# A change to a kernel

A Trainium2 kernel in raw Bass. Each change is traced through the code before it is run; then its result is given, and at the end why.

## The inputs

From the reference program:

~~~python
kernel_name = 'mk_decoder_preln_d2_seqx_r4_7573a1'
~~~

The reference program's inputs, by name, type and shape:

~~~text
x: float32 [32, 128, 256]
ctx_1024: float32 [32, 128, 256]
L0_attn_in_proj_w: float32 [512, 256]
L0_attn_in_proj_b: float32 [512]
L0_attn_conv_w: float32 [256, 1, 4]
L0_attn_conv_b: float32 [256]
L0_attn_bc_w: float32 [32, 256]
L0_attn_bc_b: float32 [32]
L0_attn_dt_w: float32 [256, 256]
L0_attn_dt_b: float32 [256]
L0_attn_A_log: float32 [256, 16]
L0_attn_D: float32 [256]
L0_attn_out_w: float32 [256, 256]
L0_attn_out_b: float32 [256]
L0_attn_ln_g: float32 [256]
L0_attn_ln_b: float32 [256]
L0_xattn_Wq: float32 [256, 256]
L0_xattn_Wk: float32 [256, 256]
L0_xattn_Wv: float32 [256, 256]
L0_ffn_norm1_w: float32 [256]
L0_ffn_norm2_w: float32 [256]
L0_ffn_wq: float32 [256, 256]
L0_ffn_wk: float32 [256, 256]
L0_ffn_wv: float32 [256, 256]
L0_ffn_wo: float32 [256, 256]
L0_ffn_router_w: float32 [256, 8]
L0_ffn_sh_gate: float32 [256, 512]
L0_ffn_sh_up: float32 [256, 512]
L0_ffn_sh_down: float32 [512, 256]
L0_ffn_e_gate: float32 [8, 256, 512]
L0_ffn_e_up: float32 [8, 256, 512]
L0_ffn_e_down: float32 [8, 512, 256]
L1_attn_Wi: float32 [256, 256]
L1_attn_bi: float32 [256]
L1_attn_Wh: float32 [256, 256]
L1_attn_bh: float32 [256]
L1_xattn_Wqkv: float32 [256, 768]
L1_xattn_bqkv: float32 [768]
L1_xattn_Wqkv_aux: float32 [256, 768]
L1_xattn_bqkv_aux: float32 [768]
L1_xattn_Wo: float32 [256, 256]
L1_xattn_bo: float32 [256]
L1_xattn_g: float32 [16]
L1_ffn_gate_w: float32 [8, 256]
L1_ffn_balance_bias: float32 [8]
L1_ffn_w1: float32 [8, 512, 256]
L1_ffn_w2: float32 [8, 256, 512]
~~~

## The kernel

This version passes the check below. Parts that the changes do not touch are left out, as marked.

~~~python
import numpy as np
import concourse.bass as bass
from concourse import mybir
from contextlib import ExitStack
F32 = mybir.dt.float32
BF16 = mybir.dt.bfloat16
U32 = mybir.dt.uint32
I32 = mybir.dt.int32
ALU = mybir.AluOpType
ACT = mybir.ActivationFunctionType
AX = mybir.AxisListType
def after(eng, sem, count):
    if not isinstance(count, int) or count > 0:
        eng.wait_ge(sem, count)
def weave(main, side):
    due = next(side, None)
    for step in main:
# ... lines 18 to 22 left out
    for _ in side:
# ... lines 24 to 26 left out
    while any(h is not None for h in heads):
# ... lines 28 to 30 left out
class Chain:
    def __init__(self, eng, sem, per, turn):
        self.eng, self.sem, self.per, self.turn, self.k = eng, sem, per, turn, 0
    def __call__(self, step):
        self.k += 1
        assert self.k <= self.per
        step.then_inc(self.sem, 1)
        self.eng.wait_ge(self.sem, self.turn * self.per + self.k)
    def turn_over(self):
        assert self.k == self.per, (self.k, self.per)
class Stage:
    def __init__(self, nc, numbers):
        self.nc, self.stack, self.numbers, self.left = nc, ExitStack(), numbers, iter(numbers)
    def take(self, name, shape, dtype=F32):
        return self.stack.enter_context(self.nc.sbuf_tensor(name, shape, dtype))
    def sem(self, name):
        return self.stack.enter_context(self.nc.semaphore(name, num=next(self.left)))
    def end(self):
        self.stack.close()
def flat(a):
    return a.rearrange("p a b -> p (a b)")
EPS, TINY = 1e-5, 1e-30
D, L, KD, NS = 256, 128, 2, 16
# ... lines 54 to 59 stand in the diff
    return a.rearrange("p (h d) -> p h d", h=NH)
def seqs(a):
    return a.rearrange("p (s t) -> p s t", s=GS)
def decoder_kernel(nc, ins, out):
    NG = ins["x"].shape[0] // GS
    ctx = ExitStack()
    def sem(name):
        return ctx.enter_context(nc.semaphore(name))
    def keep(name, shape, dtype=F32):
        return ctx.enter_context(nc.sbuf_tensor(name, shape, dtype))
    X = keep("X", [128, NG, GS, D])
    ident = keep("ident", [128, 128])
    neg_half, eps = keep("neg_half", [128, 16]), keep("eps", [128, 16])
    rms_eps, minus_one = keep("rms_eps", [128, 16]), keep("minus_one", [128, 16])
# ... lines 74 to 80 stand in the diff
    mamba_mem = Stage(nc, sem_set[0])
    m_w_sb = mamba_mem.take("m_w", [128, 2240])
    w_in = m_w_sb[:, 0:1024].rearrange("p (k o) -> p k o", k=KD)
    w_dt = m_w_sb[:, 1024:1536].rearrange("p (k o) -> p k o", k=KD)
# ... lines 85 to 96 left out
    xn = mamba_mem.take("xn", [128, 2, GS, D])
# ... lines 98 to 145 left out
    NU = KD * NS
# ... lines 147 to 173 left out
        link = Chain(dve, m_vec, 1, g)
# ... lines 175 to 190 left out
    def mamba_early_scalar(act, g, p):
# ... lines 192 to 194 left out
        for s in range(GS):
            step = nc.scalar.activation(xn[:, p, s], X[:, g, s], ACT.Identity, bias=rst[:, 0, 3, s:s + 1],
                                        scale=rst[:, 0, 1, s:s + 1])
# ... lines 198 to 224 left out
        link = Chain(dve, m_vec3, 7, g)
# ... lines 226 to 253 left out
        link(nc.vector.scalar_tensor_tensor(out=gate[:, p], in0=flat(gate_tanh), scalar=1.0, in1=flat(half_gate),
                                            op0=ALU.add, op1=ALU.mult))
# ... lines 256 to 406 left out
        link = Chain(dve, m_vec2, 1, g)
# ... lines 408 to 448 left out
        link = Chain(pool, m_pool2, 4, g)
# ... lines 450 to 479 left out
    def attention(tag, turn, sets, relu=False, rms=None, out_w=None):
        A = len(sets)
        UNITS = GS * A * KD
        mem = Stage(nc, sem_set[turn])
# ... lines 484 to 502 left out
        share = t("share", [128, A, NH])
        xn = t("xn", [128, 2, GS, D])
        hn = t("hn", [128, GS, D]) if rms else None
        xT = t("xT", [128, KD, GT])
# ... lines 507 to 525 left out
        loaded, ready, ctx_in, ones_set = s("loaded"), s("ready"), [s("ctx_in0"), s("ctx_in1")], s("ones_set")
        mean, scaled_by, normed, vec, pool_c = s("mean"), s("scaled_by"), s("normed"), s("vec"), s("pool_c")
        full, empty = s("full"), s("empty")
        scored, shifted, maxed, exped, turned, taken, valued, rowed, recip, parted, back_in, x_done = map(s, (
            "scored", "shifted", "maxed", "exped", "turned", "taken", "valued", "rowed", "recip", "parted",
            "back_in", "x_done"))
# ... lines 532 to 661 left out
        def front_tensor(pe, g, p):
            for j, part in enumerate(front_parts):
# ... lines 664 to 672 left out
                elif part[0] in "qk":
                    a, c = (0, part[1]) if part[0] == "q" else part[1:]
                    src = xT if part[0] == "q" or sets[a] == "x" else cT[:, p]
                    wt = halves["wq" if part[0] == "q" else f"wk{a}"]
# ... lines 677 to 680 left out
                else:
                    a, h = part[1:]
                    src = xT if sets[a] == "x" else cT[:, p]
# ... lines 684 to 697 left out
        def unit(i):
            k, rest = divmod(i, A * KD)
            return (k, *divmod(rest, KD))
        def units_tensor(pe, g, p):
            def scores(i):
                k, a, jp = unit(i)
# ... lines 704 to 718 left out
            def values(i):
                k, a, jp = unit(i)
# ... lines 721 to 740 left out
        def units_vector(dve, g, p):
            def rows(i):
# ... lines 743 to 754 left out
                dst = heads(ctx_rows[:, p, k])
# ... lines 756 to 782 left out
            def take(i):
                u = UNITS * g + i
                after(act, turned, u + 1)
                after(act, valued, u - 1)
                nc.scalar.activation(pT[:, i % 2].rearrange("p h q -> p (h q)"), flat(PS[:, 4:6]), ACT.Copy).then_inc(taken, 1)
# ... lines 788 to 868 left out
        def run(eng, front, units, back):
            def turn(g, p):
                sides = []
                if not isinstance(g, int) or g > 0:
                    sides.append(back(eng, g - 1, 1 - p))
                if not isinstance(g, int) or g + 1 < NG:
                    sides.append(front(eng, g + 1, 1 - p))
                weave(units(eng, g, p), merged(*sides))
            alone(front(eng, 0, 0))
            turn(0, 0)
            with eng.Fori(0, (NG - 2) // 2) as pair:
                turn(2 * pair + 1, 1)
                turn(2 * pair + 2, 0)
            turn(NG - 1, 1)
            alone(back(eng, NG - 1, 1))
# ... lines 884 to 886 left out
        def sync(sp):
            setup_load(sp)
            if cT is not None:
                load_ctx(sp, 0, 0)
                load_ctx(sp, 1, 1)
                with sp.Fori(0, (NG - 2) // 2) as pair:
                    load_ctx(sp, 2 * pair + 2, 0)
                    load_ctx(sp, 2 * pair + 3, 1)
        def tensor(pe):
            pe.wait_ge(loaded, 16 * n_loads)
# ... lines 897 to 900 left out
        def vector(dve):
            setup_vector(dve)
            run(dve, front_vector, units_vector, back_vector if out_w else none)
        def pool(pl):
# ... lines 905 to 917 stand in the diff
            with eng.Fori(0, NG // 2) as pair:
                for p in range(2):
                    body(2 * pair + p, p, pair)
        def vector(dve):
            def take(g, p, pair):
                dve.wait_ge(turned, g + 1)
                for c in range(KD):
                    if scale is None:
                        step = nc.vector.tensor_copy(dst_g[:, c, g], TB(p)[:, c])
                    else:
                        step = nc.vector.tensor_tensor(dst_g[:, c, g], TB(p)[:, c], scale[:, c:c + 1].broadcast_to([128, GT]), ALU.mult)
                step.then_inc(taken, 1)
            def stats(g, p, pair):
                for k in range(GS):
                    step = nc.vector.bn_stats(st[:, p, k], src[:, g, k])
                step.then_inc(vec, 1)
                dve.wait_ge(vec, g + 1)
# ... lines 935 to 937 left out
                step.then_inc(mean, 1)
            def body(g, p, pair):
                if norm:
                    stats(g, p, pair)
                take(g, p, pair)
# ... lines 943 to 950 left out
            stats(NG - 1, 1, None)
            take(NG - 2, 0, None)
            take(NG - 1, 1, None)
# ... lines 954 to 967 stand in the diff
                for k in range(GS):
                    if norm:
                        step = nc.scalar.activation(xn[:, g, k], src[:, g, k], ACT.Identity, bias=rs[:, g, 3, k:k + 1],
                                                    scale=rs[:, g, 1, k:k + 1])
                    else:
                        step = nc.scalar.activation(xn[:, g, k], src[:, g, k], ACT.Copy)
                step.then_inc(normed, 1)
            first(0)
            first(1)
            with act.Fori(0, NG // 2 - 1) as pair:
                for p in range(2):
                    g = 2 * pair + p + 2
# ... lines 980 to 985 stand in the diff
                        if norm:
                            step = nc.scalar.activation(xn[:, p, k], src[:, g, k], ACT.Identity, bias=rs[:, p, 3, k:k + 1],
                                                        scale=rs[:, p, 1, k:k + 1])
                        else:
                            step = nc.scalar.activation(xn[:, p, k], src[:, g, k], ACT.Copy)
                    step.then_inc(normed, 1)
        spare_s = t("spare_s", [128, 1])
        def tensor(pe):
            def turn(g, p):
                pe.wait_ge(normed, g + 1)
# ... lines 996 to 999 left out
                step.then_inc(turned, 1)
            turn(0, 0)
            turn(1, 1)
# ... lines 1003 to 1009 stand in the diff
        TURNS = L // (2 * WIN)
        mem = Stage(nc, sem_set[turn])
        t = lambda name, shape: mem.take(f"{tag}_{name}", shape)
        s = lambda name: mem.sem(f"{tag}_{name}")
# ... lines 1014 to 1016 left out
        xT = t("xT", [128, KD, B * L])
        ring = t("ring", [128, KD, B, 2 * WIN])
        HS = t("HS", [128, KD, B, L])
        loaded, bias_set, pre, copied, summed, turned, added = map(
            s, ("loaded", "bias_set", "pre", "copied", "summed", "turned", "added"))
        tanhed, ready = [s("tanhed0"), s("tanhed1")], [s("ready0"), s("ready1")]
        rows = feature_rows(tag + "f", mem, X, xT, norm=True)
        xT_g = xT.rearrange("p k (g r) -> p k g r", r=GT)
# ... lines 1025 to 1027 left out
        def sync(sp):
            for dst, name in ((wi, "wi"), (wh, "wh"), (bs, "b")):
                sp.dma_start(dst[:], ins[f"{tag}_{name}"]).then_inc(loaded, 16)
# ... lines 1031 to 1087 left out
        def vector(dve):
# ... lines 1089 to 1105 left out
            with dve.Fori(0, TURNS) as turn:
                for place in range(2):
                    for m in range(KD):
                        dve.wait_ge(tanhed[m], (2 * turn + place + 1) * WIN + 1)
                    nc.vector.tensor_copy(HS_w[:, :, 2 * turn + place],
                                          ring.rearrange("p k b j -> p (k b) j")[:, :, place * WIN:place * WIN + WIN]).then_inc(copied, 1)
            x_seq = X.rearrange("p g s d -> p (g s) d")
            for b in range(0, B, 2):
                dve.wait_ge(turned, b // 2 + 1)
                nc.vector.tensor_tensor(x_seq[:, b:b + 2], x_seq[:, b:b + 2],
                                        PS[:, b // 2 % 2].rearrange("p (b d) -> p b d", b=2), ALU.add).then_inc(added, 1)
            dve.wait_ge(added, B // 2)
        def pool(pl):
# ... lines 1119 to 1174 stand in the diff
            with pe.Fori(0, NG // 2) as pair:
                for p in range(2):
                    g = 2 * pair + p
                    pe.wait_ge(logit_in, g + 1)
                    for k in range(KD):
                        step = nc.tensor.matmul(PS[0:E, p], wr_k[:, k], xT_g[:, k, g], start=k == 0, stop=k == KD - 1)
                    step.then_inc(logit, 1)
            pe.wait_ge(logit_in, NG + 2)
# ... lines 1183 to 1194 stand in the diff
            dve.wait_ge(back, 1)
            if gated:
                link(V.tensor_reduce(top[:, 0], from_p, AX.X, ALU.max))
                link(V.tensor_tensor(lg[:], from_p, by_e(top[:, 0]), ALU.subtract))
                dve.sem_inc(routed, 1)
                dve.wait_ge(exped, 1)
                link(V.tensor_reduce(top[:, 1], lg[:], AX.X, ALU.add))
                link(V.reciprocal(top[:, 1], top[:, 1]))
                link(V.tensor_tensor(lg[:], lg[:], by_e(top[:, 1]), ALU.mult))
            else:
                link(V.tensor_tensor(lg[:], from_p, vec[:].unsqueeze(1).broadcast_to([128, TILES, E]), ALU.add))
                dve.sem_inc(routed, 1)
# ... lines 1207 to 1213 stand in the diff
                link(V.tensor_tensor(tmp[:], tmp[:], rank, ALU.mult))
                link(V.tensor_reduce(top[:, 4], tmp[:], AX.X, ALU.max))
# ... lines 1216 to 1221 stand in the diff
                dve.wait_ge(exped, 2)
                link(V.tensor_scalar(top[:, 0], top[:, 4], 1.0, None, ALU.add))
                link(V.reciprocal(top[:, 0], top[:, 0]))
                link(V.tensor_tensor(top[:, 1], top[:, 4], top[:, 0], ALU.mult))
            else:
                link(V.tensor_tensor(top[:, 4], top[:, 2], top[:, 3], ALU.add))
            if not gated:
                link(V.tensor_scalar(top[:, 4], top[:, 4], 1e-6, None, ALU.add))
                link(V.reciprocal(top[:, 4], top[:, 4]))
# ... lines 1231 to 1339 stand in the diff
        eng.wait_ge(passed[n], 5)
        after(eng, cleared, n)
        eng.drain()
    block = ctx.enter_context(nc.Block())
    @block.sync
    def _(sp):
        sp.dma_start(ident[:], ins["ident"]).then_inc(setup, 16)
        for t, name in ((m_w_sb, "m_w"), (m_v_sb, "m_v"), (b_bc, "m_bbc"), (m_rows, "m_rows"), (selector, "m_sel")):
            sp.dma_start(t[:], ins[name]).then_inc(m_loaded, 16)
        for g in range(NG):
            sp.dma_start(X[:, g], ins["x"][g * GS:g * GS + GS].rearrange("s t d -> t s d")).then_inc(x_first[g] if g < 2 else x_rest, 16)
        for n, st in enumerate(stages):
            sp.sem_inc(passed[n], 1)
            sp.wait_ge(passed[n], 5)
# ... lines 1354 to 1359 stand in the diff
            sp.dma_start(out[g * GS:g * GS + GS].rearrange("s t d -> t s d"), X[:, g]).then_inc(stored, 16)
        sp.wait_ge(stored, 16 * NG)
    @block.gpsimd
    def _(pool):
# ... lines 1364 to 1368 left out
        pool.wait_ge(setup, 17)
        mamba(pool, mamba_early_pool, mamba_late_pool, mamba_scan_pool, mamba_back_pool)
        for n, st in enumerate(stages):
# ... lines 1372 to 1377 stand in the diff
    def _(act):
        mamba_setup_scalar(act)
        act.wait_ge(m_half, 1)
# ... lines 1381 to 1388 left out
    def _(dve):
# ... lines 1390 to 1396 left out
    def _(pe):
# ... lines 1398 to 1406 left out
def kernel(**inputs):
# ... lines 1408 to 1412 left out
    def rows_in(w):
        k = w.shape[0] // 128
        return w.reshape(k, 128, w.shape[1]).transpose(1, 0, 2).reshape(128, -1)
    def per_row(v):
        return v.reshape(v.shape[0] // 128, 128, -1).transpose(1, 0, 2).reshape(128, -1)
    def to_all(v):
        return np.broadcast_to(v.reshape(1, -1), (128, v.size))
# ... lines 1420 to 1437 left out
    groups = seqs_n // GS
# ... lines 1439 to 1450 left out
    _, wka, wva = np.split(e["Wqkv_aux"], 3, axis=1)
    bq, bk, bv = np.split(e["bqkv"], 3)
    _, bka, bva = np.split(e["bqkv_aux"], 3)
    arrays |= {
        "e_wq": rows_in(wq), "e_wk0": rows_in(wk), "e_wv0": rows_in(wv), "e_wk1": rows_in(wka), "e_wv1": rows_in(wva),
        "e_wo": rows_in(e["Wo"]), "e_bq": per_row(bq), "e_bk0": per_row(bk), "e_bk1": per_row(bka),
        "e_bv0": to_all(bv), "e_bv1": to_all(bva), "e_bo": to_all(e["bo"]), "e_gate": to_all(e["g"]), "e_mask": strip_mask,
    }
    r = {k[8:]: v for k, v in a.items() if k.startswith("L1_attn_")}
# ... lines 1460 to 1479 stand in the diff
    out = nc.dram_tensor("out_0", a["x"].shape, F32, kind="ExternalOutput").ap()
    decoder_kernel(nc, ins, out)
    r = run(nc, [fed], core_ids=[0])
    return r.results[0]["out_0"]
~~~

## The check

Each version is built for the chip and then run in the instruction-level simulator with its race detector on. The run must end, and the outputs must be finite and agree with the reference within bounds. A version can fail by a data race, a semaphore race, a deadlock, NaN or inf, wrong values, a read of memory that it has not written, or a refusal by the build. The simulator fills memory that was never written with NaN and refuses most reads of bytes that still belong to an earlier tile. The race detector takes semaphore waits and drains, with what follows from them, as order. Queue order serves between TensorE's matmuls and transposes, except in the row-tile case below; on another engine it does not order a compute instruction's write after an earlier compute instruction's read, whatever the distance. It also counts as data races, when nothing orders them, two engines on one PSUM bank and 32-partition quadrant, reads included; two matmuls from different row tiles of one tiling mode into one bank and quadrant; and two Pool instructions in which different Q7 cores both read or both write the same 16 partitions, the cores being counted from each operand's start partition. A wait on an engine's compute instruction covers its earlier compute instructions. Most reads of SBUF or PSUM bytes last written under another tensor's name are refused, padding included.

## Change 1, to the kernel above

~~~diff
--- before.py
+++ after.py
@@ -54,6 +54,8 @@
 GS = 4
 GT = GS * L
 STAGES, SET = 7, 60
+def units_of_list(groups):
+    return 2 * groups + 7
 NH, DH = 16, 16
 RMS_EPS = 1e-6
 def heads(a):
@@ -74,7 +76,10 @@
     PS = ctx.enter_context(nc.psum_tensor("PS", [128, 8, 512], F32))
     x_first, x_rest = [sem("x_first0"), sem("x_first1")], sem("x_rest")
     setup, stored = sem("setup"), sem("stored")
-    cleared = sem("cleared")
+    cleared, zeroed, listed = sem("cleared"), sem("zeroed"), sem("listed")
+    UNITS = units_of_list(NG)
+    rows_by_expert = nc.dram_tensor("rows_by_expert", (UNITS * GT, D), F32, kind="Internal").ap()
+    out_by_expert = nc.dram_tensor("out_by_expert", (UNITS * GT, D), F32, kind="Internal").ap()
     passed = [sem(f"passed{n}") for n in range(STAGES)]
     own = passed[-1].num + 1
     sem_set = [range(own, own + SET), range(own + SET, own + 2 * SET)]
@@ -905,13 +910,14 @@
             run(pl, front_pool, units_pool, back_pool if out_w else none)
         mem.end()
         return dict(x_done=x_done, back_in=back_in, sync=sync, tensor=tensor, scalar=scalar, vector=vector, pool=pool)
-    def feature_rows(tag, mem, src, dst, norm=False, scale=None):
+    def feature_rows(tag, mem, src, dst, norm=False, scale=None, xn=None, keep_rows=None):
         t = lambda name, shape: mem.take(f"{tag}_{name}", shape)
         s = lambda name: mem.sem(f"{tag}_{name}")
-        xn = t("xn", [128, 2, GS, D])
+        xn = t("xn", [128, 2, GS, D]) if xn is None else xn
         st, mvs, rs = t("st", [128, 2, GS, 6]), t("mvs", [128, 2, GS, 2]), t("rs", [128, 2, 4, GS])
         spare = t("spare", [128, 1])
-        vec, mean, chain, scaled_by, normed, turned, taken = map(s, ("vec", "mean", "chain", "scaled_by", "normed", "turned", "taken"))
+        vec, mean, chain, scaled_by, normed, turned, taken, kept = map(s, (
+            "vec", "mean", "chain", "scaled_by", "normed", "turned", "taken", "kept"))
         TB = lambda p: PS[:, 2 * p:2 * p + 2]
         dst_g = dst.rearrange("p k (g r) -> p k g r", r=GT)
         def each(eng, body):
@@ -954,14 +960,25 @@
         def pool(pl):
             if not norm:
                 return
-            def body(g, p, pair):
+            def rstd(g, p):
                 link = Chain(pl, chain, 3, g)
                 pl.wait_ge(mean, g + 1)
                 link(nc.gpsimd.tensor_tensor(rs[:, p, 0], mvs[:, p, :, 1], eps[:, 0:GS], ALU.add))
                 link(nc.gpsimd.tensor_tensor(rs[:, p, 1], rs[:, p, 0], neg_half[:, 0:GS], ALU.pow))
                 link(nc.gpsimd.tensor_tensor(rs[:, p, 2], mvs[:, p, :, 0], rs[:, p, 1], ALU.mult))
                 nc.gpsimd.tensor_tensor(rs[:, p, 3], rs[:, p, 2], minus_one[:, 0:GS], ALU.mult).then_inc(scaled_by, 1)
-            each(pl, body)
+            def keep_group(g, p):
+                if keep_rows is not None:
+                    pl.wait_ge(normed, g + 1)
+                    nc.gpsimd.tensor_copy(keep_rows[:, g], xn[:, p]).then_inc(kept, 1)
+            rstd(0, 0)
+            rstd(1, 1)
+            with pl.Fori(0, NG // 2 - 1) as pair:
+                for p in range(2):
+                    keep_group(2 * pair + p, p)
+                    rstd(2 * pair + p + 2, p)
+            keep_group(NG - 2, 0)
+            keep_group(NG - 1, 1)
         def scalar(act):
             def first(g):
                 act.wait_ge(scaled_by, g + 1) if norm else None
@@ -980,6 +997,8 @@
                     if norm:
                         act.wait_ge(scaled_by, g + 1)
                     act.wait_ge(normed, g)
+                    if keep_rows is not None:
+                        act.wait_ge(kept, g - 1)
                     act.wait_ge(turned, g - 1)
                     nc.scalar.activation(spare_s[:], eps[:, 0:1], ACT.Copy)
                     for k in range(GS):
@@ -1003,7 +1022,7 @@
             with pe.Fori(0, NG // 2 - 1) as pair:
                 for p in range(2):
                     turn(2 * pair + p + 2, p)
-        return dict(vector=vector, pool=pool, scalar=scalar, tensor=tensor, taken=taken)
+        return dict(vector=vector, pool=pool, scalar=scalar, tensor=tensor, taken=taken, kept=kept)
     def recurrence(tag, turn):
         WIN = 8
         B = NG * GS
@@ -1119,56 +1138,70 @@
             rows["pool"](pl)
         mem.end()
         return dict(sync=sync, tensor=tensor, scalar=scalar, vector=vector, pool=pool)
-    def experts(tag, turn, src, gated):
+    def experts(tag, turn, src, gated, rows_by_expert, out_by_expert, listed):
         E = 8
-        SH = 1 if gated else 0
-        N = E + SH
+        SHN = NG if gated else 0
+        UNITS = units_of_list(NG)
         F, FC = 512, 4
         TILES = NG * GS
         mem = Stage(nc, sem_set[turn])
-        t = lambda name, shape: mem.take(f"{tag}_{name}", shape)
+        t = lambda name, shape, dtype=F32: mem.take(f"{tag}_{name}", shape, dtype)
         s = lambda name: mem.sem(f"{tag}_{name}")
-        UPS = KD * F if gated else 0
-        WN = KD * F + UPS + FC * D
+        UPS = (2 if gated else 1) * KD * F
+        WN = UPS + FC * D
         w = t("w", [128, 2, WN])
         w_gate = w[:, :, 0:KD * F].rearrange("p r (k f) -> p r k f", k=KD)
-        w_up = w[:, :, KD * F:2 * KD * F].rearrange("p r (k f) -> p r k f", k=KD)
-        w_down = w[:, :, KD * F + UPS:].rearrange("p r (f d) -> p r f d", f=FC)
+        w_up = w[:, :, UPS - KD * F:UPS].rearrange("p r (k f) -> p r k f", k=KD)
+        w_down = w[:, :, UPS:].rearrange("p r (f d) -> p r f d", f=FC)
         wr = t("wr", [128, KD * E])
         vec = t("v", [128, KD if gated else E])
+        const = t("const", [128, 128 + E + NG + UNITS])
+        before_me = const[:, 0:128]
+        order = const[:, 128:128 + E]
+        whole = const[:, 128 + E:128 + E + NG]
+        unit_no = const[:, 128 + E + NG:]
+        rows_full = src if gated else t("rows_full", [128, NG, GS, D])
         xT = t("xT", [128, KD, NG * GT])
         xT_g = xT.rearrange("p k (g r) -> p k g r", r=GT)
-        lT = t("lT", [E, NG * GT])
+        big = t("big", [128, 2 * GS * 2 * D])
+        lT = big[0:E, 0:NG * GT]
         lT_g = lT.rearrange("e (g r) -> e g r", r=GT)
-        order = t("order", [128, E])
+        ones = t("ones", [128, 128])
         lg = t("lg", [128, TILES, E])
         tmp = t("tmp", [128, TILES, E])
         best = t("best", [128, 2, TILES, E])
-        top = t("top", [128, 6, TILES])
-        share = t("share", [128, NG, GS, N])
-        share_now = t("share_now", [128, GS])
+        chosen, total, until, place, first_of = (t(n, [128, E, TILES]) for n in ("chosen", "total", "until", "place", "first_of"))
+        filled, units_e, last_e, base_e = t("filled", [128, E, NG]), t("units_e", [128, E]), t("last_e", [128, E]), t("base_e", [128, E])
+        ones_e = t("ones_e", [128, E])
+        passed_e, expert_f, expert_i = t("passed_e", [128, UNITS, E]), t("expert_f", [128, UNITS]), t("expert_i", [128, UNITS], I32)
+        top = t("top", [128, 5, TILES])
+        slot_f = t("slot_f", [128, TILES, 2])
+        slot = t("slot", [128, NG, GS, 2], I32)
+        share = t("share", [128, NG, GS, 2])
+        slot_now, share_now = t("slot_now", [128, 2, GS, 2], I32), t("share_now", [128, 2, GS, 2])
+        staged_rows = t("staged_rows", [128, 2, GS, D])
+        unit_rows = t("unit_rows", [128, 2, GS, D])
+        unit_T = t("unit_T", [128, 2, KD, GT])
+        mark = t("mark", [128, 1])
         act_b = t("act_b", [128, 2, GT])
-        hid = t("hid", [128, FC, GT])
-        rows = feature_rows(tag + "f", mem, src, xT, norm=not gated, scale=vec if gated else None)
+        hid = t("hid", [128, 2, FC, GT])
+        y_rows = t("y_rows", [128, 2, GS, D])
+        y_got = big.rearrange("p (r k j d) -> p r k j d", r=2, k=GS, j=2)
+        rows = feature_rows(tag + "f", mem, src, xT, norm=not gated, scale=vec if gated else None,
+                            xn=staged_rows, keep_rows=None if gated else rows_full)
         GB = lambda c: PS[:, 2 * (c % 2)]
         UB = lambda c: PS[:, 2 * (c % 2) + 1]
-        DB = PS[:, 4:8, 0:D]
-        loaded, w_in = s("loaded"), [s("w_in0"), s("w_in1")]
-        logit, logit_in, back, routed, exped, link_s = map(s, ("logit", "logit_in", "back", "routed", "exped", "link"))
-        full, silued, hidden, down, added, shared_now = map(s, ("full", "silued", "hidden", "down", "added", "share_now"))
-        def load(sp, k, p):
-            after(sp, down, FC * NG * (k - 1))
-            sp.dma_start(w[:, p], ins[f"{tag}_w"][k]).then_inc(w_in[p], 16)
-        def sync(sp):
-            for dst, name in ((wr, "wr"), (vec, "v"), (order, "order")):
-                sp.dma_start(dst[:], ins[f"{tag}_{name}"]).then_inc(loaded, 16)
-            load(sp, 0, 0)
-            load(sp, 1, 1)
-            with sp.Fori(0, N // 2 - 1) as pair:
-                load(sp, 2 * pair + 2, 0)
-                load(sp, 2 * pair + 3, 1)
-            if N % 2:
-                load(sp, N - 1, 0)
+        DB = PS[:, 4:6].rearrange("p b (s d) -> p (b s) d", s=2)
+        TB = PS[:, 6:8]
+        list_units = rows_by_expert.rearrange("(u r p) d -> p u r d", p=128, r=GS)
+        out_units = out_by_expert.rearrange("(u r p) d -> p u r d", p=128, r=GS)
+        loaded, w_gu, w_dn = s("loaded"), [s("w_gu0"), s("w_gu1")], [s("w_dn0"), s("w_dn1")]
+        logit, logit_in, back, routed, exped, link_s, chose, ranked, placed = map(s, (
+            "logit", "logit_in", "back", "routed", "exped", "link", "chose", "ranked", "placed"))
+        full, silued, hidden, down, taken, turned, turned_in = map(s, (
+            "full", "silued", "hidden", "down", "taken", "turned", "turned_in"))
+        staged, in_list, row_in, y_out = s("staged"), [s("in_list0"), s("in_list1")], [s("row_in0"), s("row_in1")], [s("y_out0"), s("y_out1")]
+        asked, got, share_set, halved, combined = s("asked"), [s("got0"), s("got1")], s("share_set"), s("halved"), s("combined")
         def router_tensor(pe):
             pe.wait_ge(rows["taken"], NG)
             wr_k = wr.rearrange("p (k e) -> p k e", k=KD)
@@ -1183,12 +1216,21 @@
             for n in range(TILES):
                 step = nc.tensor.transpose(PS[:, 7, n * E:n * E + E], lT[:, n * L:n * L + L], ident[0:E, 0:E])
             step.then_inc(back, 1)
+        def rank_tensor(pe):
+            pe.wait_ge(chose, 1)
+            nc.tensor.matmul(PS[:, 4, 0:E * TILES], before_me, chosen.rearrange("p e n -> p (e n)"), start=True, stop=True)
+            nc.tensor.matmul(PS[:, 5, 0:E * TILES], ones[:], chosen.rearrange("p e n -> p (e n)"), start=True, stop=True).then_inc(ranked, 1)
         def router_vector(dve):
+            nc.vector.memset(ones_e[:], 1.0).then_inc(link_s, 1)
+            nc.vector.memset(first_of[:], 1.0).then_inc(link_s, 1)
+            dve.wait_ge(link_s, 2)
+            nc.vector.memset(first_of[:, :, 0:1], 0.0).then_inc(link_s, 1)
             with dve.Fori(0, NG // 2) as pair:
                 for p in range(2):
                     dve.wait_ge(logit, 2 * pair + p + 1)
                     nc.vector.tensor_copy(lT_g[:, 2 * pair + p], PS[0:E, p]).then_inc(logit_in, 1)
             link = Chain(dve, link_s, 99, 0)
+            link.k = 3
             V = nc.vector
             by_e = lambda a: a.unsqueeze(2).broadcast_to([128, TILES, E])
             from_p = PS[:, 7, 0:TILES * E].rearrange("p (n e) -> p n e", e=E)
@@ -1207,7 +1249,7 @@
                 dve.wait_ge(exped, 1)
                 link(V.tensor_scalar(lg[:], lg[:], 1.0, None, ALU.add))
                 link(V.reciprocal(lg[:], lg[:]))
-            rank = order[:].unsqueeze(1).broadcast_to([128, TILES, E])
+            rank = order.unsqueeze(1).broadcast_to([128, TILES, E])
             for j in range(2):
                 link(V.tensor_reduce(top[:, 2 + j], lg[:], AX.X, ALU.max))
                 link(V.tensor_tensor(tmp[:], lg[:], by_e(top[:, 2 + j]), ALU.is_equal))
@@ -1216,6 +1258,8 @@
                 link(V.tensor_tensor(best[:, j], tmp[:], by_e(top[:, 4]), ALU.is_equal))
                 if j == 0:
                     link(V.scalar_tensor_tensor(out=lg[:], in0=best[:, 0], scalar=-2.0, in1=lg[:], op0=ALU.mult, op1=ALU.add))
+            link(V.tensor_tensor(chosen.rearrange("p e n -> p n e"), best[:, 0], best[:, 1], ALU.add))
+            dve.sem_inc(chose, 1)
             if gated:
                 link(V.tensor_tensor(top[:, 4], top[:, 3], top[:, 2], ALU.subtract))
                 dve.sem_inc(routed, 1)
@@ -1231,109 +1275,286 @@
                 for j in range(2):
                     step = V.tensor_tensor(top[:, j], top[:, 2 + j], top[:, 4], ALU.mult)
                 link(step)
-            V.tensor_tensor(best[:, 0], best[:, 0], by_e(top[:, 0]), ALU.mult)
-            link(V.tensor_tensor(best[:, 1], best[:, 1], by_e(top[:, 1]), ALU.mult))
-            out_s = share.rearrange("p g s n -> p (g s) n")
-            if SH:
-                V.memset(out_s[:, :, 0:1], 1.0)
-            V.tensor_tensor(out_s[:, :, SH:N], best[:, 0], best[:, 1], ALU.add).then_inc(shared_now, 1)
-            dve.wait_ge(shared_now, 1)
+            share_t = share.rearrange("p g s j -> p (g s) j")
+            for j in range(2):
+                link(V.tensor_copy(share_t[:, :, j], top[:, j]))
+            dve.wait_ge(ranked, 1)
+            ranks = lambda b: PS[:, b, 0:E * TILES].rearrange("p (e n) -> p e n", e=E)
+            flat_e = lambda a: a.rearrange("p e n -> p (e n)")
+            link(V.tensor_copy(total[:], ranks(5)))
+            link(V.tensor_tensor_scan(flat_e(until), flat_e(first_of), flat_e(total), 0.0, ALU.mult, ALU.add))
+            link(V.tensor_tensor(filled[:], until[:, :, TILES - 1:TILES].broadcast_to([128, E, NG]),
+                                 whole.unsqueeze(1).broadcast_to([128, E, NG]), ALU.is_gt))
+            link(V.tensor_reduce(units_e[:], filled[:], AX.X, ALU.add))
+            link(V.tensor_tensor_scan(last_e[:], ones_e[:], units_e[:], 0.0, ALU.mult, ALU.add))
+            link(V.tensor_tensor(base_e[:], last_e[:], units_e[:], ALU.subtract))
+            link(V.tensor_scalar(base_e[:], base_e[:], float(GT), None, ALU.mult))
+            link(V.tensor_tensor(place[:], until[:], total[:], ALU.subtract))
+            link(V.tensor_tensor(place[:], place[:], ranks(4), ALU.add))
+            link(V.tensor_tensor(place[:], place[:], base_e[:].unsqueeze(2).broadcast_to([128, E, TILES]), ALU.add))
+            for j in range(2):
+                link(V.tensor_tensor(tmp[:], best[:, j], place.rearrange("p e n -> p n e"), ALU.mult))
+                link(V.tensor_reduce(slot_f[:, :, j], tmp[:], AX.X, ALU.add))
+            link(V.tensor_copy(slot.rearrange("p g s j -> p (g s) j"), slot_f[:]))
+            link(V.tensor_tensor(passed_e[:], unit_no.unsqueeze(2).broadcast_to([128, UNITS, E]),
+                                 last_e[:].unsqueeze(1).broadcast_to([128, UNITS, E]), ALU.is_ge))
+            link(V.tensor_reduce(expert_f[:], passed_e[:], AX.X, ALU.add))
+            link(V.tensor_scalar(expert_f[:], expert_f[:], float(E - 1), None, ALU.min))
+            link(V.tensor_copy(expert_i[:], expert_f[:]))
+            dve.sem_inc(placed, 1)
         def router_scalar(act):
             act.wait_ge(routed, 1)
             nc.scalar.activation(lg[:], lg[:], ACT.Exp, scale=1.0 if gated else -1.0).then_inc(exped, 1)
             if gated:
                 act.wait_ge(routed, 2)
                 nc.scalar.activation(top[:, 4], top[:, 4], ACT.Exp).then_inc(exped, 1)
-        def go_down(pe, u, f, p):
-            if f == 0:
-                after(pe, added, u)
-            pe.wait_ge(hidden, u * FC + (f + 1))
-            for r in range(GS):
-                step = nc.tensor.matmul(DB[:, r], hid[:, f, r * L:r * L + L], w_down[:, p, f], start=f == 0, stop=f == FC - 1)
-            step.then_inc(down, 1)
-        def unit_tensor(pe, u, g, k, p, before):
+        def to_list_pool(pl):
+            if not gated:
+                pl.wait_ge(rows["kept"], NG)
+            pl.wait_ge(placed, 1)
+            pl.wait_ge(listed, 16 * UNITS)
+            def group(turn, p):
+                g = 2 * turn + p
+                after(pl, in_list[p], 16 * 2 * GS * turn)
+                nc.gpsimd.tensor_copy(staged_rows[:, p], rows_full[:, g])
+                nc.gpsimd.tensor_copy(slot_now[:, p], slot[:, g]).then_inc(staged, 1)
+                pl.wait_ge(staged, g + 1)
+                nc.gpsimd.tensor_tensor(mark[:], eps[:, 0:1], eps[:, 0:1], ALU.add)
+                for k in range(GS):
+                    for j in range(2):
+                        nc.gpsimd.indirect_dma_start(
+                            rows_by_expert, bass.IndirectOffsetOnAxis(slot_now[:, p, k, j:j + 1], 0),
+                            staged_rows[:, p, k], None).then_inc(in_list[p], 16)
+            group(0, 0)
+            group(0, 1)
+            with pl.Fori(0, NG // 2 - 1) as turn:
+                group(turn + 1, 0)
+                group(turn + 1, 1)
+        def collect_pool(pl):
+            for p in range(2):
+                pl.wait_ge(y_out[p], 16 * ((UNITS + 1 - p) // 2 + 1))
+            with pl.Fori(0, NG // 2) as pair:
+                for p in range(2):
+                    g = 2 * pair + p
+                    pl.wait_ge(combined, g + 1)
+                    nc.gpsimd.tensor_copy(slot_now[:, p], slot[:, g]).then_inc(asked, 1)
+                    pl.wait_ge(asked, g + 1)
+                    nc.gpsimd.tensor_tensor(mark[:], eps[:, 0:1], eps[:, 0:1], ALU.add)
+                    for k in range(GS):
+                        for j in range(2):
+                            nc.gpsimd.indirect_dma_start(
+                                y_got[:, p, k, j], None, out_by_expert,
+                                bass.IndirectOffsetOnAxis(slot_now[:, p, k, j:j + 1], 0)).then_inc(got[p], 16)
+        def collect_vector(dve):
+            dve.sem_inc(combined, 2)
+            with dve.Fori(0, NG // 2) as pair:
+                for p in range(2):
+                    g = 2 * pair + p
+                    dve.wait_ge(combined, g + 2)
+                    nc.vector.tensor_copy(share_now[:, p], share[:, g]).then_inc(share_set, 1)
+                    dve.wait_ge(share_set, g + 1)
+                    dve.wait_ge(got[p], 16 * 2 * GS * (pair + 1))
+                    for j in range(2):
+                        for k in range(GS):
+                            step = nc.vector.scalar_tensor_tensor(
+                                out=X[:, g, k], in0=y_got[:, p, k, j], scalar=share_now[:, p, k, j:j + 1], in1=X[:, g, k],
+                                op0=ALU.mult, op1=ALU.add)
+                        step.then_inc((halved, combined)[j], 1)
+                        if j == 0:
+                            dve.wait_ge(halved, g + 1)
+        def output_tensor(pe, v, kind, at, p, r):
+            for q in range(GS):
+                if q == 0:
+                    pe.wait_ge(hidden, v * FC + FC)
+                    pe.wait_ge(taken, 2 * v + 1)
+                if q == 2:
+                    pe.wait_ge(taken, 2 * v + 2)
+                if q == 0 and kind == "list":
+                    wait_ring(pe, w_dn, at, r)
+                for f in range(FC):
+                    step = nc.tensor.matmul(DB[:, q], hid[:, p, f, q * L:q * L + L], w_down[:, r, f], start=f == 0, stop=f == FC - 1)
+                if q % 2:
+                    step.then_inc(down, 1)
+        def wait_ring(pe, sems, j, r):
+            extra = 1 if SHN and r == 0 else 0
+            if isinstance(j, int):
+                pe.wait_ge(sems[r], 16 * (j // 2 + 1 + extra))
+            else:
+                pe.wait_ge(sems[r], 8 * (j - (j_parity(r))) + 16 * (1 + extra))
+        def j_parity(r):
+            return 1 - r if SHN else r
+        def ring_of(jp):
+            return 1 - jp if SHN else jp
+        def turn_rows(pe, j, jp):
+            if isinstance(j, int):
+                pe.wait_ge(row_in[jp], 16 * (j // 2 + 1))
+            else:
+                pe.wait_ge(row_in[jp], 8 * (j - jp) + 16)
+            after(pe, turned_in, j)
+            for c in range(KD):
+                for k in range(GS):
+                    step = nc.tensor.transpose(TB[:, c, k * L:k * L + L], unit_rows[:, jp, k, c * 128:c * 128 + 128], ident[:])
+            step.then_inc(turned, 1)
+        def unit_tensor(pe, u, kind, at, p, r, before, ahead):
             for f in range(FC):
                 after(pe, hidden, u * FC + (f - 1))
+                if f == 0 and kind == "list":
+                    wait_ring(pe, w_gu, at, r)
+                    pe.wait_ge(turned_in, at + 1)
                 for b, wt in ((GB(f), w_gate), (UB(f), w_up))[:2 if gated else 1]:
                     for c in range(KD):
-                        step = nc.tensor.matmul(b, wt[:, p, c, f * 128:f * 128 + 128], xT_g[:, c, g], start=c == 0, stop=c == KD - 1)
+                        x = xT_g[:, c, at] if kind == "shared" else unit_T[:, p, c]
+                        step = nc.tensor.matmul(b, wt[:, r, c, f * 128:f * 128 + 128], x, start=c == 0, stop=c == KD - 1)
                 step.then_inc(full, 1)
-                if f:
-                    go_down(pe, u, f - 1, p)
-                elif before is not None:
-                    go_down(pe, u - 1, FC - 1, before[2])
-        def unit_scalar(act, u, g, k, p, before):
+                if f == 0 and before is not None:
+                    output_tensor(pe, u - 1, *before)
+                if f == 1 and ahead:
+                    turn_rows(pe, at + 1, 1 - p)
+        def take_rows(act, j, jp):
+            act.wait_ge(turned, j + 1)
+            for c in range(KD):
+                step = nc.scalar.activation(unit_T[:, jp, c], TB[:, c], ACT.Copy, scale=vec[:, c:c + 1] if gated else 1.0)
+            step.then_inc(turned_in, 1)
+        def unit_scalar(act, u, kind, at, p, r, before, ahead):
             for f in range(FC):
                 if gated:
                     after(act, hidden, u * FC + (f - 1))
                 else:
-                    after(act, down, u * FC + (f - FC + 1))
+                    after(act, down, 2 * u)
                 act.wait_ge(full, u * FC + (f + 1))
                 if gated:
                     nc.scalar.activation(act_b[:, f % 2], GB(f), ACT.Silu).then_inc(silued, 1)
                 else:
-                    nc.scalar.activation(hid[:, f], GB(f), ACT.Silu).then_inc(hidden, 1)
-        def unit_vector(dve, u, g, k, p, before):
+                    nc.scalar.activation(hid[:, p, f], GB(f), ACT.Silu).then_inc(hidden, 1)
+                if f == 1 and ahead:
+                    take_rows(act, at + 1, 1 - p)
+        def unit_vector(dve, u, kind, at, p, r, before, ahead):
             for f in range(FC):
                 if gated:
-                    after(dve, down, u * FC + (f - FC + 1))
+                    if f == 0:
+                        after(dve, down, 2 * u)
                     dve.wait_ge(silued, u * FC + (f + 1))
-                    nc.vector.tensor_tensor(hid[:, f], act_b[:, f % 2], UB(f), ALU.mult).then_inc(hidden, 1)
+                    nc.vector.tensor_tensor(hid[:, p, f], act_b[:, f % 2], UB(f), ALU.mult).then_inc(hidden, 1)
                 if f == 0 and before is not None:
-                    add(dve, u - 1, *before)
-        def add(dve, u, g, k, p):
-            after(dve, added, u)
-            nc.vector.tensor_copy(share_now[:], share[:, g, :, k]).then_inc(shared_now, 1)
-            dve.wait_ge(shared_now, u + 2)
-            dve.wait_ge(down, u * FC + FC)
-            for r in range(GS):
-                step = nc.vector.scalar_tensor_tensor(out=X[:, g, r], in0=DB[:, r], scalar=share_now[:, r:r + 1], in1=X[:, g, r],
-                                                      op0=ALU.mult, op1=ALU.add)
-            step.then_inc(added, 1)
-        def run(eng, unit, last):
-            def expert(k, p, loads):
-                if eng is nc.tensor:
-                    eng.wait_ge(w_in[p], 16 * loads)
-                first = isinstance(k, int) and k == 0
-                unit(eng, k * NG, 0, k, p, None if first else (NG - 1, k - 1, 1 - p))
-                with eng.Fori(0, NG - 1) as n:
-                    unit(eng, k * NG + n + 1, n + 1, k, p, (n, k, p))
-            expert(0, 0, 1)
-            with eng.Fori(0, (N - 1) // 2) as pair:
-                expert(2 * pair + 1, 1, pair + 1)
-                expert(2 * pair + 2, 0, pair + 2)
-            if N % 2 == 0:
-                expert(N - 1, 1, N // 2)
-            last(eng)
+                    output_vector(dve, u - 1, *before)
+        def output_vector(dve, v, kind, at, p, r):
+            if kind == "list":
+                turns = 16 * (at // 2) if isinstance(at, int) else 8 * (at - p)
+                dve.wait_ge(y_out[p], turns + 16)
+            for h in range(2):
+                dve.wait_ge(down, 2 * v + (h + 3))
+                o = DB[:, 2 * h:2 * h + 2]
+                if kind == "shared":
+                    step = nc.vector.tensor_tensor(X[:, at, 2 * h:2 * h + 2], X[:, at, 2 * h:2 * h + 2], o, ALU.add)
+                else:
+                    step = nc.vector.tensor_copy(y_rows[:, p, 2 * h:2 * h + 2], o)
+                step.then_inc(taken, 1)
+        def run(eng, unit, output, first_rows):
+            SHR = lambda g, gp: ("shared", g, gp, 0)
+            LST = lambda j, jp: ("list", j, jp, ring_of(jp))
+            if SHN:
+                unit(eng, 0, *SHR(0, 0), None, False)
+                with eng.Fori(0, NG // 2 - 1) as pair:
+                    unit(eng, 2 * pair + 1, *SHR(2 * pair + 1, 1), SHR(2 * pair, 0), False)
+                    unit(eng, 2 * pair + 2, *SHR(2 * pair + 2, 0), SHR(2 * pair + 1, 1), False)
+                unit(eng, NG - 1, *SHR(NG - 1, 1), SHR(NG - 2, 0), False)
+            first_rows(eng, 0, 0)
+            unit(eng, SHN, *LST(0, 0), SHR(NG - 1, 1) if SHN else None, True)
+            with eng.Fori(0, (UNITS - 3) // 2) as pair:
+                j = 2 * pair + 1
+                unit(eng, j + SHN, *LST(j, 1), LST(j - 1, 0), True)
+                unit(eng, j + (SHN + 1), *LST(j + 1, 0), LST(j, 1), True)
+            unit(eng, SHN + UNITS - 2, *LST(UNITS - 2, 1), LST(UNITS - 3, 0), True)
+            unit(eng, SHN + UNITS - 1, *LST(UNITS - 1, 0), LST(UNITS - 2, 1), False)
+            output(eng, SHN + UNITS - 1, *LST(UNITS - 1, 0))
+        def load_rows(sp, j, jp):
+            after(sp, turned, j - 1)
+            sp.dma_start(unit_rows[:, jp], list_units[:, j]).then_inc(row_in[jp], 16)
+        def load_weights(sp, j, r, expert, at_part):
+            u = j + SHN
+            if at_part == 0:
+                after(sp, full, FC * (u - 1))
+                sp.dma_start(w[:, r, 0:UPS], ins[f"{tag}_w"][expert][:, 0:UPS]).then_inc(w_gu[r], 16)
+            else:
+                sp.wait_ge(down, 2 * u)
+                sp.dma_start(w[:, r, UPS:], ins[f"{tag}_w"][expert][:, UPS:]).then_inc(w_dn[r], 16)
+        def store_out(sp, j, jp):
+            sp.wait_ge(taken, 2 * (j + SHN) + 4)
+            sp.dma_start(out_units[:, j], y_rows[:, jp]).then_inc(y_out[jp], 16)
+        def expert_of(sp, j):
+            return sp.value_load(expert_i[:].unsqueeze(2)[0:1, j], min_val=0, max_val=E - 1)
+        def sync(sp):
+            for dst, name in ((wr, "wr"), (vec, "v"), (const, "const")):
+                sp.dma_start(dst[:], ins[f"{tag}_{name}"]).then_inc(loaded, 16)
+            if SHN:
+                sp.dma_start(w[:, 0, 0:UPS], ins[f"{tag}_w"][E][:, 0:UPS]).then_inc(w_gu[0], 16)
+                sp.dma_start(w[:, 0, UPS:], ins[f"{tag}_w"][E][:, UPS:]).then_inc(w_dn[0], 16)
+            sp.wait_ge(placed, 1)
+            e = expert_of(sp, 0)
+            for sems, lo, hi in ((w_gu, 0, UPS), (w_dn, UPS, WN)):
+                sp.dma_start(w[:, ring_of(0), lo:hi], ins[f"{tag}_w"][e][:, lo:hi]).then_inc(sems[ring_of(0)], 16)
+            for p in range(2):
+                sp.wait_ge(in_list[p], 16 * 2 * GS * (NG // 2))
+            load_rows(sp, 0, 0)
+            def step(j, jp, store=True):
+                load_rows(sp, j + 1, 1 - jp)
+                e = expert_of(sp, j + 1)
+                load_weights(sp, j + 1, ring_of(1 - jp), e, 0)
+                load_weights(sp, j + 1, ring_of(1 - jp), e, 1)
+                if store:
+                    store_out(sp, j - 1, 1 - jp)
+            step(0, 0, False)
+            with sp.Fori(0, (UNITS - 3) // 2) as pair:
+                step(2 * pair + 1, 1)
+                step(2 * pair + 2, 0)
+            step(UNITS - 2, 1)
+            store_out(sp, UNITS - 2, 1)
+            store_out(sp, UNITS - 1, 0)
         def tensor(pe):
             pe.wait_ge(loaded, 48)
             rows["tensor"](pe)
             router_tensor(pe)
-            run(pe, unit_tensor, lambda pe: go_down(pe, N * NG - 1, FC - 1, (N - 1) % 2))
+            rank_tensor(pe)
+            if SHN:
+                pe.wait_ge(w_gu[0], 16)
+                pe.wait_ge(w_dn[0], 16)
+            run(pe, unit_tensor, output_tensor, turn_rows)
         def scalar(act):
             rows["scalar"](act)
             router_scalar(act)
-            run(act, unit_scalar, lambda act: None)
+            run(act, unit_scalar, lambda *a: None, take_rows)
         def vector(dve):
             dve.wait_ge(loaded, 48)
+            nc.vector.memset(ones[:], 1.0)
             dve.sem_inc(logit_in, 2)
+            dve.sem_inc(taken, 2)
+            dve.sem_inc(down, 2)
+            for p in range(2):
+                dve.sem_inc(y_out[p], 16)
             rows["vector"](dve)
             router_vector(dve)
-            run(dve, unit_vector, lambda dve: add(dve, N * NG - 1, NG - 1, N - 1, 0))
-            dve.wait_ge(added, N * NG)
+            run(dve, unit_vector, output_vector, lambda *a: None)
+            dve.wait_ge(taken, 2 * (SHN + UNITS) + 2)
+            collect_vector(dve)
+            dve.wait_ge(combined, NG + 2)
         def pool(pl):
             rows["pool"](pl)
+            to_list_pool(pl)
+            collect_pool(pl)
         mem.end()
         return dict(sync=sync, tensor=tensor, scalar=scalar, vector=vector, pool=pool)
     h_mem = Stage(nc, ())
     H = h_mem.take("H", [128, NG, GS, D])
+    z_mem = Stage(nc, ())
+    zeros = z_mem.take("zeros", [128, GS, D])
     b_attn = attention("b", 1, ["ctx"], relu=True)
     c_attn = attention("c", 0, ["x"], rms=True, out_w=True)
-    experts0 = experts("d", 1, H, True)
+    z_mem.end()
+    experts0 = experts("d", 1, H, True, rows_by_expert, out_by_expert, listed)
     h_mem.end()
     recur = recurrence("r", 0)
     e_attn = attention("e", 1, ["x", "ctx"], out_w=True)
-    experts1 = experts("f", 0, X, False)
+    experts1 = experts("f", 0, X, False, rows_by_expert, out_by_expert, listed)
     stages = [b_attn, c_attn, experts0, recur, e_attn, experts1]
     def pass_stage(eng, n):
         eng.drain().then_inc(passed[n], 1)
@@ -1354,6 +1575,10 @@
             after(sp, cleared, n)
             sp.drain()
             st["sync"](sp)
+            if n == 0:
+                sp.wait_ge(zeroed, 1)
+                with sp.Fori(0, UNITS) as u:
+                    sp.dma_start(rows_by_expert.rearrange("(u r p) d -> p u r d", p=128, r=GS)[:, u], zeros[:]).then_inc(listed, 16)
         sp.sem_inc(passed[len(stages)], 1)
         sp.wait_ge(passed[len(stages)], 5)
         for g in range(NG):
@@ -1372,6 +1597,8 @@
             pass_stage(pool, n)
             pool.sem_clear(sem_set[n % 2])
             pool.drain().then_inc(cleared, 1)
+            if n == 0:
+                nc.gpsimd.memset(zeros[:], 0.0).then_inc(zeroed, 1)
             st["pool"](pool)
         pass_stage(pool, len(stages))
     @block.scalar
@@ -1460,20 +1687,20 @@
     arrays |= {"r_wi": rows_in(r["Wi"].T), "r_wh": rows_in(r["Wh"].T),
                "r_b": np.concatenate([per_row(r["bi"]), per_row(r["bh"])], 1)}
     experts = lambda parts: np.stack([np.concatenate([rows_in(w[e]) for w in parts], 1) for e in range(8)])
-    order = to_all(np.arange(8, 0, -1, dtype=np.float32))
+    consts = np.concatenate([np.triu(np.ones((128, 128), np.float32), 1), to_all(np.arange(8, 0, -1, dtype=np.float32)),
+                             to_all(np.arange(groups, dtype=np.float32) * GT),
+                             to_all(np.arange(units_of_list(groups), dtype=np.float32))], 1)
     shared = np.concatenate([rows_in(f[n]) for n in ("sh_gate", "sh_up", "sh_down")], 1)
     n = {k[7:]: v for k, v in a.items() if k.startswith("L1_ffn_")}
     arrays |= {
-        "d_w": np.concatenate([shared[None], experts([f["e_gate"], f["e_up"], f["e_down"]])]), "d_wr": rows_in(f["router_w"]),
-        "d_v": per_row(f["norm2_w"]), "d_order": order,
+        "d_w": np.concatenate([experts([f["e_gate"], f["e_up"], f["e_down"]]), shared[None]]), "d_wr": rows_in(f["router_w"]),
+        "d_v": per_row(f["norm2_w"]), "d_const": consts,
         "f_w": experts([n["w1"].transpose(0, 2, 1), n["w2"].transpose(0, 2, 1)]), "f_wr": rows_in(n["gate_w"].T),
-        "f_v": to_all(n["balance_bias"]), "f_order": order,
+        "f_v": to_all(n["balance_bias"]), "f_const": consts,
     }
     nc = bacc.Bacc("TRN2", target_bir_lowering=False, num_devices=1)
     fed, ins = {}, {}
     for name, v in arrays.items():
-        if not (name in ("x", "ident", "ctxT") or name[0] in "mbcdref"):
-            continue
         v = np.ascontiguousarray(v)
         fed[f"in_{name}"] = v
         ins[name] = nc.dram_tensor(f"in_{name}", v.shape, mybir.dt.from_np(v.dtype), kind="ExternalInput").ap()
~~~

### Trace

1. Hunks in order.
 - `units_of_list`: 2·groups+7.
 - New semaphores `zeroed` and `listed`; DRAM `rows_by_expert` and `out_by_expert`, UNITS·GT rows each.
 - `feature_rows`: takes `xn` and `keep_rows`, adds semaphore `kept`; its Pool loop is split into `rstd` and `keep_group`; the Act loop waits on `kept`.
 - `experts`: `const`, `big` (lT and y_got), ranking tiles, `w` with two rings, `hid` doubled, DB on banks 4-5, TB on banks 6-7, new semaphores.
 - Router: `rank_tensor` on banks 4 and 5, scans, slots, `expert_i`.
 - Pool: scatter to and gather from the DRAM lists; `run` over shared units, then list units.
 - Allocation: `zeros` in `z_mem`, opened above H and ended before `experts0`.
 - Stage 0: Pool memsets `zeros`; SP issues UNITS DMAs from it.
 - Host: constants, weight order, input filter removed.

2. Sizes. `lT = big[0:E, 0:NG*GT]` has 4096 columns, so NG ≤ 8; take NG=8, UNITS=23. Expert counts sum to 8192 rows, at most 16+7 units of 512, so 23 suffice. In `experts0`: X 32768, H 32768, xT 32768, w 24576, big 16384, staged/unit_rows/unit_T/y_rows 32768, hid 16384, act_b 4096, small tiles about 14 KB. That is near 207,000 bytes against about 212,800, which fits with nearly 6 KB left. `experts1` has rows_full in place of H and a w of 16384, so it is smaller.

3. Semaphore set. Rows 8, then 5+9+7+7+1+2+3 = 42, at most 60.

4. `feature_rows`. Act at g=2 waits `kept` ≥ 1; Pool runs keep 0 (after `normed` 1), rstd 2, keep 1, rstd 3. No cycle arises. For g=7 Act waits kept 6, which is group 5, the previous holder of slot 1. `staged_rows` serves as xn; its next Pool write comes after `placed`, which follows all `taken`.

5. Ranking. `before_me` is strictly upper triangular, so the matmul counts partitions k < m. `first_of` is 0 at tile 0 and resets the scan per expert. `until - total + ranks(4) + base_e` is a unique slot. `ones` is memset with no increment, but `chose` follows a `link` wait on a later DVE instruction, which covers it. Banks 4 and 5 are rewritten by DB only after `hidden`; gated, that comes from DVE after `placed`; ungated, it follows row_in, which SP loads after `placed`.

6. Is `tmp` or `best` damaged before the slot computation? The scaling of `best` was removed, and `tmp` is rewritten from `best[:, j]` each time. `top` shrinks to 5 entries and uses indices 0 to 4.

7. Rings, gated. List j=0 uses ring 1 and waits 16. j=1 uses ring 0: 8·(1-1)+32 = 32, the shared load plus one. j=21: 16·(10+1+1)=192, eleven loads plus shared. j=22: 192, twelve loads. Overwrite: j=1 is u=9 and waits full ≥ 32 and `down` ≥ 18, so units 0-7 are finished with ring 0.

8. Can SP and PE wait on each other? Step 0 waits for unit 7's output, which PE does in unit 8 after f=0; unit 8 needs only the weights and rows of j=0. `load_rows(1)` is issued before those waits, so `turn_rows(1)` at f=1 is served. Step 1 needs turned 1, unit 8's output in unit 9, then taken 20 = 2+18. The last trip, step(21), stores 20, then 21 and 22 follow. The order advances.

9. DB. Output v waits taken 2v+1 for bank 4 and 2v+2 for bank 5; DVE waits down 2v+3 and 2v+4. With the initial 2 on both these are exact. The start flag of q=1 clears bits of the finished q=0 only, which does no harm. TB: PE waits turned_in ≥ j before transposes, and Act waits turned j+1.

10. Gather. y_out totals: p=0, 12 stores plus 1; p=1, 11 plus 1; both match `(UNITS + 1 - p) // 2 + 1`. `combined` ≥ g+1 means group g-2 is consumed, so y_got[p] and slot_now[p] are free. `halved` orders the two in-place X updates.

11. `rows_by_expert`. Scatter waits `listed` 16·UNITS; each slot is unique; SP reads after both `in_list` totals. Unused slots hold zeros or earlier finite rows.

12. Who holds the bytes of `zeros` later? `z_mem.end()` precedes `experts("d", ...)`, whose first allocation is `w = t("w", [128, 2, WN])`. The stack puts w where zeros began, directly above H. zeros is 4·256·4 = 4096 bytes per partition; `w[:, 0, 0:UPS]` is 2048·4 = 8192 bytes. The first shared load therefore overwrites zeros.

13. Is that write after the 23 DMA reads of zeros? Those DMAs increment `listed`. The only wait is `pl.wait_ge(listed, 16 * UNITS)` in `to_list_pool`, reached on Pool after `placed` in stage 2. SP does `sp.sem_inc(passed[n], 1)`, `wait_ge(passed[n], 5)`, `after(sp, cleared, n)` and `sp.drain()`, then issues `w[:, 0, 0:UPS]`. None of the printed lines waits for `listed`, and Pool's `passed[2]` increment comes before its own `listed` wait.

14. Could the shared SP queue or the drain order it? The Trainium skill's DMA page says that DMAs through the same engine are not ordered by the queue and that only the full completion semaphore shows data landed; nothing orders them across the 16 engines. A drain waits for the engine to go idle; the skill does not say that it covers DMAs in flight. Stage c's later SP loads have their own semaphore, which says nothing about the zeros transfers. Left-out waits in stages b and c cannot name `listed`, unless in lines not shown; the diff introduces it and prints all its uses.

15. Weighing. Rings, banks, counters and slots close. The open place is the reuse of `zeros` by `w`: a DMA read in stage 0 and a DMA write in stage 2 with no completion wait between them. In time the reads finish long before, so values would be right, but an order-based detector should report it. The forecast is a data race, with a fair chance of a pass if the drain or SP's queue order is counted as order.

Verdict before the run: it fails with a data race (chance of passing: 42 in 100).

### Result

The version passed the check.

## Why change 1 passed

A near version failed with a data race:

~~~text
RaceCondition: Single-core race (core 0)
WRITE(f_staged_rows) without proper synchronization with prior op READ(f_staged_rows) which is Pool instruction #461, but this WRITE is only synchronized with Pool instructions through #460.
Prior Instruction I-1424 :  PL TensorCopy wait:S[ff_normed]>=7 out=[dt.float32@f_rows_full_set+6144:[[8192, 128], [1, 1024]]] in=[dt.float32@f_staged_rows_set:[[2048, 128], [1, 1024]]]  update:S[ff_kept]++1
Current Instruction I-1441 :  PL TensorCopy out=[dt.float32@f_staged_rows_set:[[2048, 128], [1, 1024]]] in=[dt.float32@f_rows_full_set:R[Pool_tmp_1448][[8192, 128], [1, 1024]]] 
~~~

From that version to this one (the hunks that bear on the fault; 12 others are left out):

~~~diff
--- before.py
+++ after.py
@@ -1023,5 +1023,5 @@
                 for p in range(2):
                     turn(2 * pair + p + 2, p)
-        return dict(vector=vector, pool=pool, scalar=scalar, tensor=tensor, taken=taken)
+        return dict(vector=vector, pool=pool, scalar=scalar, tensor=tensor, taken=taken, kept=kept)
     def recurrence(tag, turn):
         WIN = 8
@@ -1309,20 +1310,25 @@
                 nc.scalar.activation(top[:, 4], top[:, 4], ACT.Exp).then_inc(exped, 1)
         def to_list_pool(pl):
+            if not gated:
+                pl.wait_ge(rows["kept"], NG)
             pl.wait_ge(placed, 1)
             pl.wait_ge(listed, 16 * UNITS)
-            for p in range(2):
-                pl.sem_inc(in_list[p], 16 * 2 * GS)
-            with pl.Fori(0, NG // 2) as pair:
-                for p in range(2):
-                    g = 2 * pair + p
-                    pl.wait_ge(in_list[p], 16 * 2 * GS * (pair + 1))
-                    nc.gpsimd.tensor_copy(staged_rows[:, p], rows_full[:, g])
-                    nc.gpsimd.tensor_copy(slot_now[:, p], slot[:, g]).then_inc(staged, 1)
-                    pl.wait_ge(staged, g + 1)
-                    for k in range(GS):
-                        for j in range(2):
-                            nc.gpsimd.indirect_dma_start(
-                                rows_by_expert, bass.IndirectOffsetOnAxis(slot_now[:, p, k, j:j + 1], 0),
-                                staged_rows[:, p, k], None).then_inc(in_list[p], 16)
+            def group(turn, p):
+                g = 2 * turn + p
+                after(pl, in_list[p], 16 * 2 * GS * turn)
+                nc.gpsimd.tensor_copy(staged_rows[:, p], rows_full[:, g])
+                nc.gpsimd.tensor_copy(slot_now[:, p], slot[:, g]).then_inc(staged, 1)
+                pl.wait_ge(staged, g + 1)
+                nc.gpsimd.tensor_tensor(mark[:], eps[:, 0:1], eps[:, 0:1], ALU.add)
+                for k in range(GS):
+                    for j in range(2):
+                        nc.gpsimd.indirect_dma_start(
+                            rows_by_expert, bass.IndirectOffsetOnAxis(slot_now[:, p, k, j:j + 1], 0),
+                            staged_rows[:, p, k], None).then_inc(in_list[p], 16)
+            group(0, 0)
+            group(0, 1)
+            with pl.Fori(0, NG // 2 - 1) as turn:
+                group(turn + 1, 0)
+                group(turn + 1, 1)
         def collect_pool(pl):
             for p in range(2):
~~~

The near version broke on the reuse of `staged_rows` in `experts1`. There it is `feature_rows`' `xn`, read by `nc.gpsimd.tensor_copy(keep_rows[:, g], xn[:, p]).then_inc(kept, 1)` and then overwritten in `to_list_pool` by `nc.gpsimd.tensor_copy(staged_rows[:, p], rows_full[:, g])`. The check states the rule: on an engine other than TensorE, queue order does not order a write after an earlier read.

The message pins the pair. I-1424 waits `S[ff_normed]>=7` and writes at offset 6144, which is 6·1024: group 6, slot 0, the call `keep_group(NG - 2, 0)`. I-1441 writes slot 0 in the scatter loop. Pool's tail is `rstd` for group 7, then the keeps of groups 6 and 7. Act's last turn needs `scaled_by` 8 but only `kept` 6, so `placed`, through `normed`, `turned` and `taken`, covers Pool up to the last `rstd`. That agrees with "only synchronized with Pool instructions through #460" against the read #461; the mapping of #460 is likely.

The passing version exports `kept=kept` and adds `pl.wait_ge(rows["kept"], NG)` under `if not gated:`. With NG = 8, that covers both trailing keeps. Gated, no keep copy exists.

The trace in hindsight. Step 13 set out the `zeros` reuse and step 14 refused to count the drain. `sp.drain()` stands after the five-way `passed` wait in every stage, and the check says the detector takes "semaphore waits and drains, with what follows from them, as order", but not that an SP drain waits for SP's DMAs. Waits on stage c's later SP loads may have closed the pair; no message names what did. The passing version still has this reuse with no printed SP wait on `listed` before w's load. Step 14 was false in saying that the semaphore of stage c's later SP loads "says nothing about the zeros transfers": the DMA page states that within one queue of one SDMA engine a later descriptor's completion guarantees that an earlier one has finished reading, and the hazard here is a read of `zeros`. Whether a waited-for load covers all the engines that read `zeros` depends on lines left out, so the simulator pass settles nothing for the chip (not run).

Step 4 was incomplete rather than false. It closed the `staged_rows` reuse with "its next Pool write comes after `placed`, which follows all `taken`", but `taken` says nothing of the keeps of groups 6 and 7, which follow the last `rstd`. The closing line, `pl.wait_ge(rows["kept"], NG)`, was printed and never quoted.

To carry over. When a Pool buffer gets a second use, find the wait that covers its last trailing read, since a signal from other engines may reach only an earlier Pool instruction. When forecasting this check, apply its own statement that drains count as order to an engine's compute, not to SP's DMAs in flight, and judge the chip separately.
